# A change to a kernel

A Trainium2 kernel in raw Bass. Each change is traced through the code before it is run; then its result is given, and at the end why.

## The inputs

From the reference program:

~~~python
kernel_name = 'mk_adaln_ffn_d2_seqx_r8_3db213'
~~~

The reference program's inputs, by name, type and shape:

~~~text
x: float32 [128, 32, 256]
itok_B_0_7: int32 [128]
fside_8xS_0: float32 [8, 32]
itok_B_0_6: int32 [128]
L0_cond_weights: float32 [8, 32, 32]
L0_ffn_gate_w: float32 [8, 256]
L0_ffn_w1: float32 [8, 176, 256]
L0_ffn_w2: float32 [8, 256, 176]
L0_ffn_w3: float32 [8, 176, 256]
L0_ffn_sw1: float32 [352, 256]
L0_ffn_sw2: float32 [256, 352]
L0_ffn_sw3: float32 [352, 256]
L1_cond_W: float32 [256, 256]
L1_cond_A: float32 [8, 16, 256]
L1_cond_Bm: float32 [8, 256, 16]
L1_cond_scalings: float32 [8]
L1_ffn_w_gating: float32 [2, 256, 1024]
L1_ffn_w_linear: float32 [1024, 256]
~~~

## The kernel

This version passes the check below. Parts that the changes do not touch are left out, as marked.

~~~python
from contextlib import ExitStack
import numpy as np
import concourse.bass as bass
from concourse import mybir
F32 = mybir.dt.float32
F32R = mybir.dt.float32r
BF16 = mybir.dt.bfloat16
F8 = mybir.dt.float8e4
I32 = mybir.dt.int32
ALU = mybir.AluOpType
ACT = mybir.ActivationFunctionType
AX = mybir.AxisListType
P = 128
BATCH, CH, D = 128, 32, 256
TOK = BATCH * CH
TILES = TOK // P
GT = 4
GTOK = GT * P
GROUPS = TILES // GT
BPT = P // CH
E, INNER = 8, 176
SHARED = 2 * INNER
HALF = INNER // 2
SC = 118
SCH = [(0, SC), (SC, SC), (2 * SC, SHARED - 2 * SC)]
KC = D // P
HID = 1024
HC = HID // P
# ... lines 29 to 40 stand in the diff
    sin_t = slots_in.rearrange("(i j p) f -> i p j f", j=2, p=P)
    sout_t = slots_out.rearrange("(i j p) f -> i p j f", j=2, p=P)
    sin_z = slots_in.rearrange("(p a) f -> p (a f)", p=P)
    ctx = ExitStack()
    with ctx:
        base = [(nc.sbuf_base + 63) // 64 * 64]
        def at(name, shape, dt, place=None):
            place = base if place is None else place
            size = int(np.prod(shape[1:])) * mybir.dt.size(dt)
            t = nc.alloc_sbuf_tensor_at(name, shape, dt, offset=place[0])
            place[0] += (size + 63) // 64 * 64
            return t
        def sem(name):
            return ctx.enter_context(nc.semaphore(name))
        def psum(name, shape, dt=F32):
            return ctx.enter_context(nc.psum_tensor(name, shape, dt))
        cst = at("cst", [P, C_COLS], F32)
# ... lines 58 to 60 left out
        prob = at("prob", [P, 2, TILES], F32)
        slot = at("slot", [P, 2, TILES], I32)
        amask = at("amask", [P, BATCH], F32)
        tword = at("tword", [1, QUADS], I32)
        w13h = at("w13h", [P, E, KC * SHARED], F32R)
        w13l = at("w13l", [P, E, KC * SHARED], F32R)
        w2h = at("w2h", [HALF, E, 2 * D], F32R)
        w2l = at("w2l", [HALF, E, 2 * D], F32R)
# ... lines 69 to 122 stand in the diff
        hsf = at("hsf", [SC, 2, GTOK], F32, ps_)
        hsh = at("hsh", [SC, 3, GTOK], F32R, ps_)
# ... lines 125 to 130 stand in the diff
        wlst = at("wlst", [P, HC * D], F32, pr)
        pr[0] = max(pr[0], xt_at)
# ... lines 133 to 141 left out
        pc = [after_rings]
        l1h = at("l1h", [P, 4, D], F32R, pc)
# ... lines 144 to 150 stand in the diff
        xm = at("xm", [P, 2, GT, D], F32, q)
        xmh = at("xmh", [P, KC, GTOK], F32R, q)
# ... lines 153 to 163 left out
        assert q[0] <= after_routed
        bank = [psum(f"bank{i}", [P, 512]) for i in range(8)]
        S = {}
        def s(name):
# ... lines 168 to 175 stand in the diff
                     "xr_T xr_hi xr_split up_done silr_ready hr_ready hr_T hr_hi hr_split y_done y_kept "
                     "l1_in l1_hi l1_ready y_stored "
                     "comb_a comb_done xm_T xm_hi xm_split xa_done xa_m xa_hi xa_split H_done h8_ready "
# ... lines 179 to 184 stand in the diff
        o_out = [sem(f"o_out{k}") for k in range(2)]
        ident = cst[:, C_ID:C_ID + P]
        block = ctx.enter_context(nc.Block())
        @block.sync
# ... lines 189 to 195 stand in the diff
                    sp.dma_start(gatew[:, :, :], gate).then_inc(s("gate_in"), 16)
                    sp.dma_start(scl[:, :], scal).then_inc(s("gate_in"), 16)
                if g == 2:
                    sp.dma_start(swst[:, :], sw13).then_inc(s("sw_in"), 16)
                    sp.dma_start(sw2st[:, :], sw2).then_inc(s("sw_in"), 16)
# ... lines 201 to 212 stand in the diff
                sp.wait_ge(s("xs_T"), i)
                sp.dma_start(xs[:, :, :], xt[:, bass.ds(i * GT, GT), :]).then_inc(s("xs_in"), 16)
                sp.wait_ge(s("rw_split"), i)
                sp.dma_start(rw13st[:, :], rw13[:, bass.ds(i, 1), :].rearrange("p a f -> p (a f)")).then_inc(s("rw_in"), 16)
                sp.dma_start(rw2st[:, :], rw2[:, bass.ds(i, 1), :].rearrange("p a f -> p (a f)")).then_inc(s("rw_in"), 16)
            sp.wait_ge(s("scattered"), 16 * 2 * TILES)
# ... lines 219 to 227 left out
            with sp.Fori(1, PAIRS // 2 - 1) as half:
                i = half * 2
                for k in range(2):
                    sp.wait_ge(s("xr_T"), i + k + 1)
                    sp.dma_start(xg[:, k], sin_t[bass.ds(i + k + 2, 1)].rearrange("a p j f -> p (a j) f")).then_inc(xg_in[k], 16)
                    sp.wait_ge(s("y_kept"), i + k - 1)
                    sp.dma_start(sout_t[bass.ds(i + k - 2, 1)].rearrange("a p j f -> p (a j) f"), yr[:, k].rearrange("p (j f) -> p j f", j=2)).then_inc(y_out[k], 16)
# ... lines 235 to 239 left out
            sp.sem_inc(s("y_stored"), 1)
            with sp.Fori(0, GROUPS // 2) as half:
                i = half * 2
                for k in range(2):
                    sp.wait_ge(s("fin_ready"), (i + k) * 2 + 2)
                    sp.dma_start(out_t[bass.ds(i + k, 1)].rearrange("a p j f -> p (a j) f"), fin[:, k]).then_inc(o_out[k], 16)
            for k in range(2):
                sp.wait_ge(o_out[k], 16 * GROUPS // 2)
        @block.gpsimd
        def _(pool):
# ... lines 250 to 262 stand in the diff
                                            in_=xt[:, t, :], in_offset=None).then_inc(s("scattered"), 16)
            pool.wait_ge(s("y_stored"), 1)
            def gather(g):
                if g >= 2:
                    pool.wait_ge(s("comb_done"), (g - 1) * GT)
                for j in range(GT):
                    for k, buf in enumerate((ga, gb)):
                        pool.indirect_dma_start(out=buf[:, g % 2, j, :], out_offset=None, in_=slots_out,
                                                in_offset=bass.IndirectOffsetOnAxis(slot[:, k, g * GT + j:g * GT + j + 1], 0)
# ... lines 272 to 286 left out
                if g + 2 < GROUPS:
                    gather(g + 2)
# ... lines 289 to 311 stand in the diff
                    act.wait_ge(s("u_done"), i * 3)
                for c in range(KC):
                    act.activation(xsh[:, c, :], bank[4 + c][:, :], ACT.Copy).then_inc(s("xs_hi"), 1)
            def shared_act(i, first=False):
                for c, (_, rows) in enumerate(SCH):
# ... lines 317 to 320 left out
                    act.activation(sil[0:rows, b, :], bank[b][0:rows, :], ACT.Silu).then_inc(s("sil_ready"), 1)
# ... lines 322 to 324 left out
                    act.activation(hsh[0:rows, c, :], hsf[0:rows, b, :], ACT.Copy).then_inc(s("hh_ready"), 1)
            def routed_weight_hi(i):
# ... lines 327 to 337 stand in the diff
                shared_x_hi(i + 1)
                routed_weight_hi(i)
# ... lines 340 to 356 left out
            act.wait_ge(s("scattered"), 16 * 2 * TILES)
# ... lines 358 to 417 left out
        def _(dve):
            def stand(g, col):
                if not isinstance(g, int):
                    dve.tensor_copy(spare[:, col:col + 1], cst[:, 0:1])
            links = [0]
            def link(ins):
                links[0] += 1
                ins.then_inc(s("c_link"), 1)
# ... lines 426 to 459 stand in the diff
                for h in range(2):
                    dve.wait_ge(s("T_done"), i * 2 + h + 1)
                    dve.tensor_copy(xtT[:, 2 * h:2 * h + 2].rearrange("p a b c -> p (a b c)"),
                                    bank[3 + h][:, :]).then_inc(s("xtT_ready"), 1)
            def keep_logits(i):
# ... lines 465 to 548 stand in the diff
                                      ALU.mult).then_inc(s("h_ready"), 1)
                    dve.wait_ge(s("hh_ready"), i * 3 + c + 1)
                    dve.tensor_tensor(hsl[0:rows, c, :], hsf[0:rows, b, :], hsh[0:rows, c, :].bitcast(F32),
                                      ALU.subtract).then_inc(s("hs_split"), 1)
            def add_shared(i):
                for h in range(2):
                    dve.wait_ge(s("z_done"), i * 2 + h + 1)
                    rows = xres[:, bass.ds(i * GT + 2 * h, 2), :].rearrange("p a b -> p (a b)")
                    dve.tensor_tensor(rows, rows, bank[6 + h][:, :], ALU.add).then_inc(s("z_added"), 1)
            def routed_weight_lo(i):
                dve.wait_ge(s("rw_hi"), i + 1)
                for st, hi, lo in ((rw13st, w13h, w13l), (rw2st, w2h, w2l)):
# ... lines 561 to 568 stand in the diff
                add_shared(i)
            shared_mul(GROUPS - 1)
            routed_weight_lo(GROUPS - 1)
            add_shared(GROUPS - 1)
            def routed_x_lo(i, k):
                dve.wait_ge(s("xr_hi"), i + 1)
                dve.tensor_tensor(xgl[:, k, :], bank[2 + k][:, :], xgh[:, k, :].bitcast(F32),
                                  ALU.subtract).then_inc(s("xr_split"), 1)
            def routed_mul(i):
                for j in range(2):
                    dve.wait_ge(s("silr_ready"), 2 * i + j + 1)
                    dve.tensor_tensor(hr[:, j, :], silr[:, j, :], bank[j][:, INNER:2 * INNER],
                                      ALU.mult).then_inc(s("hr_ready"), 1)
            def routed_h_lo(i):
                dve.wait_ge(s("hr_hi"), i + 1)
                dve.tensor_tensor(hrl[:, :], bank[4][0:HALF, :], hrh[:, :].bitcast(F32),
                                  ALU.subtract).then_inc(s("hr_split"), 1)
# ... lines 586 to 689 left out
        def _(pe):
            def stand(g, bk):
                if not isinstance(g, int):
                    pe.matmul(bank[bk][0:32, 0:2], onesc[:, 0:32], onesc[:, 0:2], start=True, stop=True)
            def three(dst, ah, al, bh, bl, first, last):
# ... lines 695 to 721 stand in the diff
                        pe.wait_ge(s("xtT_ready"), i * 2)
# ... lines 723 to 729 stand in the diff
                pe.wait_ge(s("xtT_ready"), i * 2 + 2)
                if not first:
                    pe.wait_ge(s("logit_kept"), i)
                for j in range(GT):
                    for c in range(KC):
# ... lines 735 to 766 stand in the diff
                    pe.wait_ge(s("xs_split"), i * KC)
                for c in range(KC):
                    for j in range(GT):
                        ins = pe.transpose(bank[4 + c][:, j * P:(j + 1) * P], xs[:, j, c * P:(c + 1) * P], ident)
                ins.then_inc(s("xs_T"), 1)
            def shared_up(i, first=False):
                pe.wait_ge(s("xs_split"), (i + 1) * KC)
                for c, (r0, rows) in enumerate(SCH):
                    for bk, off, done in ((c % 2, 0, "g_done"), (2 + c % 2, SHARED, "u_done")):
                        if c >= 2 or not first:
                            pe.wait_ge(s("sil_ready" if bk < 2 else "h_ready"), i * 3 + (c - 1 if c >= 2 else 0))
                        for k in range(KC):
                            col = off + r0
                            ins = three(bank[bk][0:rows, :], sw13h[:, k, col:col + rows], sw13l[:, k, col:col + rows],
# ... lines 781 to 788 stand in the diff
                        ins = three(bank[6 + j // 2][:, (j % 2) * D:(j % 2 + 1) * D],
                                    hsh[0:rows, c, j * P:(j + 1) * P], hsl[0:rows, c, j * P:(j + 1) * P],
                                    sw2h[0:rows, c, :], sw2l[0:rows, c, :], c == 0 and j % 2 == 0, c == 2)
                        if c == 2 and j % 2 == 1:
                            ins.then_inc(s("z_done"), 1)
            shared_T(0, True)
# ... lines 795 to 800 stand in the diff
                shared_T(i + 1)
# ... lines 802 to 804 left out
            def routed_T(i, k, first=False):
# ... lines 806 to 808 left out
                for j in range(2):
                    for c in range(KC):
                        col = (j * KC + c) * P
                        ins = pe.transpose(bank[2 + k][:, col:col + P], xg[:, k, j, c * P:(c + 1) * P], ident)
                ins.then_inc(s("xr_T"), 1)
            def routed_up(i, k, experts, first=False):
# ... lines 815 to 817 left out
                for j in range(2):
                    for c in range(KC):
# ... lines 820 to 822 left out
                        ins = three(bank[j][:, 0:SHARED], xgh[:, k, x_at], xgl[:, k, x_at], wh, wl, c == 0, c == KC - 1)
                    ins.then_inc(s("up_done"), 1)
            def routed_hT(i, first=False):
# ... lines 826 to 828 left out
                for j in range(2):
                    for c in range(2):
                        col = (j * 2 + c) * P
                        ins = pe.transpose(bank[4][0:HALF, col:col + P], hr[:, j, c * HALF:(c + 1) * HALF], ident)
                ins.then_inc(s("hr_T"), 1)
            def routed_down(i, k, experts, first=False):
# ... lines 835 to 837 left out
                for j in range(2):
                    for c in range(2):
# ... lines 840 to 842 left out
                        ins = three(bank[5 + k][:, j * D:(j + 1) * D], hrh[:, h_at], hrl[:, h_at], wh, wl,
# ... lines 844 to 897 left out
            def ffn_up(g, k, c, first):
# ... lines 899 to 904 left out
                for half, bk, done in ((0, b, "gate_done"), (1, 2 + b, "up2_done")):
                    for kk in range(KC):
                        ins = pe.matmul(bank[bk][:, :], wg8[:, kk, half, c * P:(c + 1) * P], h8[:, k, kk, :],
                                        start=(kk == 0), stop=(kk == KC - 1))
                    ins.then_inc(s(done), 1)
            def ffn_down(g, first):
# ... lines 911 to 914 left out
                for j in range(GT):
                    for c in range(HC):
                        ins = pe.matmul(bank[6 + j // 2][:, (j % 2) * D:(j % 2 + 1) * D], act8[:, c, j * P:(j + 1) * P],
# ... lines 918 to 935 left out
            with pe.Fori(0, GROUPS // 2 - 1) as half:
                for k in range(2):
                    ffn(half * 2 + 1 + k, 1 - k)
            ffn(GROUPS - 1, 1, last=True)
def _constants():
    c = np.zeros((P, C_COLS), np.float32)
# ... lines 942 to 951 stand in the diff
    c[:, C_J:C_PACK] = np.arange(SLOT_TILES)
    c[:, C_PACK:] = E ** (np.arange(SLOT_TILES) % 4)
    return c
def _by_partition(a, parts=P):
    k = a.shape[-2] // parts
    a = a.reshape(*a.shape[:-2], k, parts, a.shape[-1])
    return np.moveaxis(a, -2, 0)
def kernel(x, itok_B_0_7, fside_8xS_0, itok_B_0_6, L0_cond_weights, L0_ffn_gate_w, L0_ffn_w1, L0_ffn_w2, L0_ffn_w3,
# ... lines 960 to 965 left out
    for c, (r0, rows) in enumerate(SCH):
        sw2[c, :rows] = L0_ffn_sw2.T[r0:r0 + rows]
    table = np.concatenate([L0_cond_weights.reshape(E * CH, CH), fside_8xS_0.reshape(E * CH, 1), np.zeros((E * CH, 1), f)], 1)
    l1w = np.stack([L1_cond_W.T[:P], L1_cond_W.T[P:],
                    np.concatenate([L1_cond_A.reshape(P, D).T[:P], L1_cond_A.reshape(P, D).T[P:]], 1),
                    L1_cond_Bm.transpose(0, 2, 1).reshape(P, D)], 1)
# ... lines 972 to 978 stand in the diff
        "sw2": sw2.transpose(1, 0, 2).reshape(SC, -1),
        "rw13": _by_partition(np.concatenate([L0_ffn_w1, L0_ffn_w3], 1).transpose(0, 2, 1)).reshape(P, E, -1),
        "rw2": _by_partition(L0_ffn_w2.transpose(0, 2, 1), HALF).reshape(HALF, E, -1),
        "l1w": l1w,
        "scal": np.repeat(L1_cond_scalings, 16).reshape(P, 1),
        "wgate": _by_partition(L1_ffn_w_gating).transpose(0, 2, 1, 3).reshape(P, -1),
# ... lines 985 to 993 left out
    slots_in = nc.dram_tensor("slots_in", (SLOT_TILES * P, D), F32).ap()
# ... lines 995 to 998 left out
~~~

## The check

Each version is built for the chip and then run in the instruction-level simulator with its race detector on. The run must end, and the outputs must be finite and agree with the reference within bounds. A version can fail by a data race, a semaphore race, a deadlock, NaN or inf, wrong values, a read of memory that it has not written, or a refusal by the build. The simulator fills memory that was never written with NaN and refuses most reads of bytes that still belong to an earlier tile. The race detector takes semaphore waits and drains, with what follows from them, as order. Queue order serves between TensorE's matmuls and transposes, except in the row-tile case below; on another engine it does not order a compute instruction's write after an earlier compute instruction's read, whatever the distance. It also counts as data races, when nothing orders them, two engines on one PSUM bank and 32-partition quadrant, reads included; two matmuls from different row tiles of one tiling mode into one bank and quadrant; and two Pool instructions in which different Q7 cores both read or both write the same 16 partitions, the cores being counted from each operand's start partition. A wait on an engine's compute instruction covers its earlier compute instructions. Most reads of SBUF or PSUM bytes last written under another tensor's name are refused, padding included.

## Change 1, to the kernel above

~~~diff
--- before.py
+++ after.py
@@ -29,12 +29,13 @@
 SLOT_TILES = 2 * TILES + E
 PAIRS = SLOT_TILES // 2
 QUADS = SLOT_TILES // 4
-ZCOLS = SLOT_TILES * D // 4
+ZCOLS = SLOT_TILES * D // GROUPS
 TROW = 34
-C_ID, C_LOW, C_CH, C_BLK, C_N0, C_N1, C_N16, C_DESC, C_EXCL, C_J = 0, 128, 256, 288, 292, 293, 294, 296, 304, 368
+C_ID, C_LOW, C_BLK, C_CH, C_N16, C_DESC, C_EXCL, C_J = 0, 128, 256, 260, 261, 264, 272, 336
 C_PACK = C_J + SLOT_TILES
 C_COLS = C_PACK + SLOT_TILES
 FP8_MAX = 240.0
+COND = ((0, 1), (2, 6))
 def adaln_ffn(nc, ids, consts, table, x, gate, sw13, sw2, rw13, rw2, l1w, scal, wgate, wlin, out, slots_in, slots_out):
     x_t = x.rearrange("(g j p) f -> g p j f", j=GT, p=P)
     out_t = out.rearrange("(g j p) f -> g p j f", j=GT, p=P)
@@ -69,54 +70,29 @@
         after_routed = base[0]
         xt_at = base[0]
         xt = at("xt", [P, TILES, D], F32)
-        sw13h = at("sw13h", [P, KC, 2 * SHARED], F32R)
-        sw13l = at("sw13l", [P, KC, 2 * SHARED], F32R)
-        sw2h = at("sw2h", [SC, 3, D], F32R)
-        sw2l = at("sw2l", [SC, 3, D], F32R)
         ring_at = base[0]
+        top_at = (nc.sbuf_usable_end - 8 * (KC * 2 * SHARED + 3 * D)) // 64 * 64
+        top = [top_at]
+        sw13h = at("sw13h", [P, KC, 2 * SHARED], F32R, top)
+        sw13l = at("sw13l", [P, KC, 2 * SHARED], F32R, top)
+        sw2h = at("sw2h", [SC, 3, D], F32R, top)
+        sw2l = at("sw2l", [SC, 3, D], F32R, top)
         pa = [ring_at]
         zero = at("zero", [P, ZCOLS], F32, [after_routed - 8 * (KC * SHARED * E + 2 * D * E)])
         idi = at("idi", [P, 2, BATCH], I32, pa)
         idf = at("idf", [P, 2, BATCH], F32, pa)
-        eqs = at("eqs", [P, 2, BATCH], F32, pa)
-        tab = at("tab", [P, 2, TROW], F32, pa)
-        tabh = at("tabh", [P, 2, TROW], F32R, pa)
-        tabl = at("tabl", [P, 2, TROW], F32R, pa)
+        sel = at("sel", [P, TILES, BPT], F32, pa)
+        subj = at("subj", [P, TILES], F32, pa)
+        rowi = at("rowi", [P, TILES], I32, pa)
+        wrow = at("wrow", [P, TILES, TROW], F32, pa)
         gatew = at("gatew", [P, KC, E], F32, pa)
         scl = at("scl", [P, 1], F32, pa)
-        oneh = at("oneh", [P, 2, GT * BPT, CH], F32R, pa)
         bd = at("bd", [P, GT, BPT, CH], F32, pa)
-        biasc = at("biasc", [P, GT], F32, pa)
-        xtr = at("xtr", [P, GT, D], F32, pa)
+        xtr = at("xtr", [P, 2, GT, D], F32, pa)
         xtT = at("xtT", [P, GT, KC, P], F32, pa)
-        lowb = at("lowb", [P, P], BF16, pa)
-        onesb = at("onesb", [P, P], BF16, pa)
         swst = at("swst", [P, KC * 2 * SHARED], F32, pa)
         sw2st = at("sw2st", [SC, 3 * D], F32, pa)
-        logit = at("logit", [P, TILES, E], F32, pa)
-        r1 = at("r1", [P, TILES, E], F32, pa)
-        r2 = at("r2", [P, TILES, E], F32, pa)
-        r3 = at("r3", [P, TILES, E], F32, pa)
-        oh1 = at("oh1", [P, TILES, E], F32, pa)
-        oh2 = at("oh2", [P, TILES, E], F32, pa)
-        ohb = at("ohb", [P, TILES, E], BF16, pa)
-        cntb = at("cntb", [P, E], BF16, pa)
-        s1 = at("s1", [P, TILES], F32, pa)
-        s2 = at("s2", [P, TILES], F32, pa)
-        s3 = at("s3", [P, 2, TILES], F32, pa)
-        n1 = at("n1", [P, E], I32, pa)
-        n2 = at("n2", [P, E], I32, pa)
-        nt = at("nt", [P, E], F32, pa)
-        nn = at("nn", [P, E, E], F32, pa)
-        start = at("start", [P, E], F32, pa)
-        end = at("end", [P, E], F32, pa)
-        te1 = at("te1", [1, SLOT_TILES, E], F32, pa)
-        te2 = at("te2", [1, SLOT_TILES], F32, pa)
-        te3 = at("te3", [1, SLOT_TILES], F32, pa)
-        quad = at("quad", [1, QUADS], F32, pa)
-        two = at("two", [1, QUADS], F32, pa)
         ps_ = [ring_at]
-        xs = at("xs", [P, GT, D], F32, ps_)
         xsh = at("xsh", [P, KC, GTOK], F32R, ps_)
         xsl = at("xsl", [P, KC, GTOK], F32R, ps_)
         sil = at("sil", [SC, 2, GTOK], F32, ps_)
@@ -125,6 +101,35 @@
         hsl = at("hsl", [SC, 3, GTOK], F32R, ps_)
         rw13st = at("rw13st", [P, KC * SHARED], F32, ps_)
         rw2st = at("rw2st", [HALF, 2 * D], F32, ps_)
+        assert pa[0] <= ps_[0]
+        xs = at("xs", [P, GT, D], F32, ps_)
+        pq = [ps_[0]]
+        lowb = at("lowb", [P, P], BF16, pq)
+        onesb = at("onesb", [P, P], BF16, pq)
+        logit = at("logit", [P, TILES, E], F32, pq)
+        te_at = [pq[0]]
+        r1 = at("r1", [P, TILES, E], F32, pq)
+        r2 = at("r2", [P, TILES, E], F32, pq)
+        r3 = at("r3", [P, TILES, E], F32, pq)
+        oh1 = at("oh1", [P, TILES, E], F32, pq)
+        oh2 = at("oh2", [P, TILES, E], F32, pq)
+        ohb = at("ohb", [P, TILES, E], BF16, pq)
+        cntb = at("cntb", [P, E], BF16, pq)
+        s1 = at("s1", [P, TILES], F32, pq)
+        s2 = at("s2", [P, TILES], F32, pq)
+        s3 = at("s3", [P, 2, TILES], F32, pq)
+        n1 = at("n1", [P, E], I32, pq)
+        n2 = at("n2", [P, E], I32, pq)
+        nt = at("nt", [P, E], F32, pq)
+        nn = at("nn", [P, E, E], F32, pq)
+        start = at("start", [P, E], F32, pq)
+        end = at("end", [P, E], F32, pq)
+        te1 = at("te1", [1, SLOT_TILES, E], F32, te_at)
+        te2 = at("te2", [1, SLOT_TILES], F32, te_at)
+        te3 = at("te3", [1, SLOT_TILES], F32, te_at)
+        quad = at("quad", [1, QUADS], F32, te_at)
+        two = at("two", [1, QUADS], F32, te_at)
+        assert pq[0] <= top_at, (pq[0], top_at)
         pr = [xt_at]
         l1st = at("l1st", [P, 4, D], F32, pr)
         wgst = at("wgst", [P, KC * 2 * HID], F32, pr)
@@ -144,7 +149,7 @@
         l1l = at("l1l", [P, 4, D], F32R, pc)
         wg8 = at("wg8", [P, KC, 2, HID], F8, pc)
         wl8 = at("wl8", [P, HC, D], F8, pc)
-        assert max(pa[0], ps_[0], pc[0], base[0]) <= nc.sbuf_usable_end, (pa[0], ps_[0], pc[0], nc.sbuf_usable_end)
+        assert pc[0] <= top_at, (pc[0], top_at)
         q = [after_routed - 8 * (KC * SHARED * E + 2 * D * E)]
         ga = at("ga", [P, 2, GT, D], F32, q)
         gb = at("gb", [P, 2, GT, D], F32, q)
@@ -168,8 +173,8 @@
             if name not in S:
                 S[name] = sem(name)
             return S[name]
-        for name in ("ids_in const_in table_in gate_in sw_in x_ready zeroed c_link c_prep oneh_ready wg_ready bd_ready "
-                     "cond_done xt_ready xt_kept T_done xtT_ready logit_psum logit_kept "
+        for name in ("ids_in const_in gate_in sw_in x_ready rows_ready zeroed c_link c_prep rowi_ready bd_ready "
+                     "cond_done xt_ready T_done xtT_ready logit_psum logit_kept "
                      "m_sub m_exp r_ob r_rank r_link r_slots r_expert sw_hi sw_split scattered "
                      "xs_in xs_T xs_hi xs_split g_done u_done sil_ready h_ready hh_ready hs_split z_done z_added "
                      "rw_in rw_hi rw_split "
@@ -179,6 +184,8 @@
                      "gate_done up2_done gel_ready ff1_ready act_ready act8_ready down_done ob_ready fin_ready").split():
             s(name)
         x_in = [sem(f"x_in{g}") for g in range(GROUPS)]
+        w_in = [sem(f"w_in{g}") for g in range(GROUPS)]
+        xt_kept = [sem(f"xt_kept{k}") for k in range(2)]
         xg_in = [sem(f"xg_in{k}") for k in range(2)]
         y_out = [sem(f"y_out{k}") for k in range(2)]
         yg_in = [sem(f"yg_in{k}") for k in range(2)]
@@ -189,7 +196,6 @@
         def _(sp):
             sp.dma_start(cst[:, :], consts).then_inc(s("const_in"), 16)
             sp.dma_start(idi[:, :, :], ids.partition_broadcast(P)).then_inc(s("ids_in"), 16)
-            sp.dma_start(tab[:, :, :], table).then_inc(s("table_in"), 16)
             for g in range(GROUPS):
                 sp.dma_start(xres[:, g * GT:(g + 1) * GT, :], x_t[g]).then_inc(x_in[g], 16)
                 if g == 0:
@@ -201,12 +207,17 @@
             for g in range(GROUPS):
                 sp.wait_ge(x_in[g], 16)
                 sp.sem_inc(s("x_ready"), 1)
-            with sp.Fori(0, GROUPS) as i:
-                sp.wait_ge(s("xt_ready"), i * GT + GT)
-                sp.dma_start(xt[:, bass.ds(i * GT, GT), :], xtr[:, :, :]).then_inc(s("xt_kept"), 16)
-            sp.wait_ge(s("xt_kept"), 16 * GROUPS)
-            sp.wait_ge(s("r_expert"), 1)
+            sp.wait_ge(s("c_prep"), 3)
+            with sp.Fori(0, GROUPS // 2) as half:
+                for k in range(2):
+                    i = half * 2 + k
+                    sp.wait_ge(s("xt_ready"), i * GT + GT)
+                    sp.dma_start(xt[:, bass.ds(i * GT, GT), :], xtr[:, k]).then_inc(xt_kept[k], 16)
+                    sp.dma_start(sin_z[:, bass.ds(i * ZCOLS, ZCOLS)], zero[:, :]).then_inc(s("zeroed"), 16)
+            for k in range(2):
+                sp.wait_ge(xt_kept[k], 16 * GROUPS // 2)
             sp.dma_start(xs[:, :, :], xt[:, 0:GT, :]).then_inc(s("xs_in"), 16)
+            sp.wait_ge(s("sw_split"), 1)
             sp.dma_start(rw13st[:, :], rw13[:, 0, :]).then_inc(s("rw_in"), 16)
             sp.dma_start(rw2st[:, :], rw2[:, 0, :]).then_inc(s("rw_in"), 16)
             with sp.Fori(1, GROUPS) as i:
@@ -250,13 +261,20 @@
             pool.memset(onesc[:, :], 1.0).then_inc(s("c_prep"), 1)
             pool.memset(onesb[:, :], 1.0).then_inc(s("c_prep"), 1)
             pool.memset(zero[:, :], 0.0).then_inc(s("c_prep"), 1)
-            pool.wait_ge(s("c_prep"), 3)
-            pool.wait_ge(s("x_ready"), GROUPS)
-            for a in range(4):
-                pool.dma_start(sin_z[:, a * ZCOLS:(a + 1) * ZCOLS], zero[:, :]).then_inc(s("zeroed"), 16)
-            pool.wait_ge(s("zeroed"), 16 * 4)
+            pool.wait_ge(s("rowi_ready"), 1)
+            for g in range(GROUPS):
+                for t in range(g * GT, (g + 1) * GT):
+                    pool.indirect_dma_start(out=wrow[:, t, :], out_offset=None, in_=table,
+                                            in_offset=bass.IndirectOffsetOnAxis(rowi[:, t:t + 1], 0)).then_inc(w_in[g], 16)
+                if g >= 1:
+                    pool.wait_ge(w_in[g - 1], 16 * GT)
+                    pool.sem_inc(s("rows_ready"), 1)
+            pool.wait_ge(w_in[GROUPS - 1], 16 * GT)
+            pool.sem_inc(s("rows_ready"), 1)
             pool.wait_ge(s("r_slots"), 1)
-            pool.wait_ge(s("xt_kept"), 16 * GROUPS)
+            pool.wait_ge(s("zeroed"), 16 * GROUPS)
+            for k in range(2):
+                pool.wait_ge(xt_kept[k], 16 * GROUPS // 2)
             for t in range(TILES):
                 for k in range(2):
                     pool.indirect_dma_start(out=slots_in, out_offset=bass.IndirectOffsetOnAxis(slot[:, k, t:t + 1], 0),
@@ -289,23 +307,23 @@
             final(GROUPS - 1)
         @block.scalar
         def _(act):
-            def conditioned(i, first=False):
-                act.wait_ge(s("bd_ready"), i + 1)
-                if not first:
-                    act.wait_ge(s("xt_kept"), i * 16)
-                    act.wait_ge(s("T_done"), i * 2)
+            def conditioned(i, k):
+                if not isinstance(i, int) or i >= 2:
+                    act.wait_ge(xt_kept[k], i * 8 - 8 * k)
+                    act.wait_ge(s("T_done"), i * 2 - 2)
                 for j in range(GT):
                     act.wait_ge(s("cond_done"), i * GT + j // 2 * 2 + 2)
-                    act.activation(xtr[:, j, :], bank[j // 2][:, (j % 2) * D:(j % 2 + 1) * D], ACT.Identity,
-                                   bias=biasc[:, j:j + 1]).then_inc(s("xt_ready"), 1)
-            conditioned(0, True)
-            with act.Fori(1, GROUPS) as i:
-                conditioned(i)
+                    act.activation(xtr[:, k, j, :], bank[COND[k][j // 2]][:, (j % 2) * D:(j % 2 + 1) * D], ACT.Identity,
+                                   bias=wrow[:, bass.ds(i * GT + j, 1), CH:CH + 1].rearrange("p a b -> p (a b)")
+                                   ).then_inc(s("xt_ready"), 1)
+            conditioned(0, 0)
+            conditioned(1, 1)
             act.wait_ge(s("sw_in"), 32)
             act.activation(sw13h[:, :, :].rearrange("p a b -> p (a b)"), swst[:, :], ACT.Copy)
             act.activation(sw2h[:, :, :].rearrange("p a b -> p (a b)"), sw2st[:, :], ACT.Copy).then_inc(s("sw_hi"), 1)
-            act.wait_ge(s("m_sub"), 1)
-            act.activation(r2[:, :, :], r1[:, :, :], ACT.Exp).then_inc(s("m_exp"), 1)
+            with act.Fori(1, GROUPS // 2) as half:
+                for k in range(2):
+                    conditioned(half * 2 + k, k)
             def shared_x_hi(i, first=False):
                 act.wait_ge(s("xs_T"), i + 1)
                 if not first:
@@ -327,11 +345,12 @@
                 act.wait_ge(s("rw_in"), (i + 1) * 32)
                 act.activation(w13h[:, bass.ds(i, 1), :].rearrange("p a f -> p (a f)"), rw13st[:, :], ACT.Copy)
                 act.activation(w2h[:, bass.ds(i, 1), :].rearrange("p a f -> p (a f)"), rw2st[:, :], ACT.Copy).then_inc(s("rw_hi"), 1)
-            act.wait_ge(s("r_expert"), 1)
-            act.wait_ge(s("zeroed"), 16 * 4)
             shared_x_hi(0, True)
+            act.wait_ge(s("m_sub"), 1)
+            act.activation(r2[:, :, :], r1[:, :, :], ACT.Exp).then_inc(s("m_exp"), 1)
             shared_act(0, True)
             shared_x_hi(1)
+            act.wait_ge(s("zeroed"), 16 * GROUPS)
             routed_weight_hi(0)
             with act.Fori(1, GROUPS - 1) as i:
                 shared_act(i)
@@ -426,34 +445,23 @@
                 dve.wait_ge(s("c_link"), links[0])
             dve.wait_ge(s("ids_in"), 16)
             dve.wait_ge(s("const_in"), 16)
+            link(dve.tensor_copy(idf[:, :, :], idi[:, :, :]))
+            link(dve.tensor_tensor(sel[:, :, :], idf[:, 0, :].rearrange("p (t b) -> p t b", b=BPT),
+                                   cst[:, C_BLK:C_BLK + BPT].unsqueeze(1).broadcast_to([P, TILES, BPT]), ALU.mult))
+            link(dve.tensor_reduce(subj[:, :], sel[:, :, :], AX.X, ALU.add))
+            dve.tensor_scalar(rowi[:, :], subj[:, :], float(CH), cst[:, C_CH:C_CH + 1], ALU.mult, ALU.add
+                              ).then_inc(s("rowi_ready"), 1)
             dve.tensor_copy(lowb[:, :], cst[:, C_LOW:C_LOW + P])
-            link(dve.tensor_copy(idf[:, :, :], idi[:, :, :]))
-            for c in range(2):
-                dve.tensor_scalar(eqs[:, c, :], idf[:, 0, :], cst[:, C_N0 + c:C_N0 + c + 1], None, ALU.is_equal)
-            dve.wait_ge(s("table_in"), 16)
-            link(dve.tensor_copy(tabh[:, :, :], tab[:, :, :]))
-            link(dve.tensor_tensor(tabl[:, :, :], tab[:, :, :], tabh[:, :, :].bitcast(F32), ALU.subtract))
-            def one_hot(i, first=False):
-                if not first:
-                    dve.wait_ge(s("wg_ready"), i)
-                nb = GT * BPT
-                for c in range(2):
-                    ins = dve.tensor_tensor(
-                        oneh[:, c], eqs[:, c, bass.ds(i * nb, nb)].unsqueeze(2).broadcast_to([P, nb, CH]),
-                        cst[:, C_CH:C_CH + CH].unsqueeze(1).broadcast_to([P, nb, CH]), ALU.mult)
-                ins.then_inc(s("oneh_ready"), 1)
-            def block_diagonal(i, first=False):
-                dve.wait_ge(s("wg_ready"), i + 1)
-                if not first:
+            def block_diagonal(i):
+                if isinstance(i, int) and i == 0:
+                    dve.wait_ge(w_in[0], 16 * GT)
+                else:
+                    dve.wait_ge(s("rows_ready"), i + 1)
                     dve.wait_ge(s("cond_done"), i * GT)
-                rows = bank[2][:, 0:GT * TROW].rearrange("p (j c) -> p j c", j=GT)
-                for j in range(GT):
-                    dve.tensor_tensor(
-                        bd[:, j], rows[:, j, 0:CH].unsqueeze(1).broadcast_to([P, BPT, CH]),
-                        cst[:, C_BLK:C_BLK + BPT].unsqueeze(2).broadcast_to([P, BPT, CH]), ALU.mult)
-                if not first:
-                    dve.wait_ge(s("xt_ready"), i * GT)
-                dve.tensor_copy(biasc[:, :], rows[:, :, CH]).then_inc(s("bd_ready"), 1)
+                dve.tensor_tensor(
+                    bd[:, :, :, :], wrow[:, bass.ds(i * GT, GT), 0:CH].unsqueeze(2).broadcast_to([P, GT, BPT, CH]),
+                    cst[:, C_BLK:C_BLK + BPT].unsqueeze(1).unsqueeze(3).broadcast_to([P, GT, BPT, CH]), ALU.mult
+                    ).then_inc(s("bd_ready"), 1)
             def keep_xT(i, first=False):
                 if not first:
                     dve.wait_ge(s("logit_psum"), i)
@@ -465,84 +473,35 @@
                 dve.wait_ge(s("logit_psum"), i + 1)
                 dve.tensor_copy(logit[:, bass.ds(i * GT, GT), :].rearrange("p a b -> p (a b)"),
                                 bank[5][:, 0:GT * E]).then_inc(s("logit_kept"), 1)
-            one_hot(0, True)
-            block_diagonal(0, True)
-            one_hot(1)
+            def keep_xT_logits(i):
+                keep_xT(i)
+                keep_logits(i - 1)
+            block_diagonal(0)
             block_diagonal(1)
-            keep_xT(0, True)
-            with dve.Fori(1, GROUPS - 1) as i:
-                one_hot(i + 1)
-                block_diagonal(i + 1)
-                keep_logits(i - 1)
-                keep_xT(i)
-            keep_logits(GROUPS - 2)
-            keep_xT(GROUPS - 1)
             dve.wait_ge(s("gate_in"), 32)
             dve.tensor_scalar(amask[:, :], idf[:, 1, :], cst[:, C_N16:C_N16 + 1], scl[:, 0:1], ALU.is_equal, ALU.mult)
-            keep_logits(GROUPS - 1)
-            def over_e(v):
-                return v.unsqueeze(2).broadcast_to([P, TILES, E])
-            desc = cst[:, C_DESC:C_DESC + E].unsqueeze(1).broadcast_to([P, TILES, E])
-            dve.wait_ge(s("logit_kept"), GROUPS)
-            link(dve.tensor_reduce(s1[:, :], logit[:, :, :], AX.X, ALU.max))
-            dve.tensor_tensor(r1[:, :, :], logit[:, :, :], over_e(s1[:, :]), ALU.subtract).then_inc(s("m_sub"), 1)
+            block_diagonal(2)
+            keep_xT(0, True)
             dve.wait_ge(s("sw_in"), 32)
             dve.wait_ge(s("sw_hi"), 1)
             dve.tensor_tensor(sw13l[:, :, :].rearrange("p a b -> p (a b)"), swst[:, :],
                               sw13h[:, :, :].bitcast(F32).rearrange("p a b -> p (a b)"), ALU.subtract)
             dve.tensor_tensor(sw2l[:, :, :].rearrange("p a b -> p (a b)"), sw2st[:, :],
                               sw2h[:, :, :].bitcast(F32).rearrange("p a b -> p (a b)"), ALU.subtract).then_inc(s("sw_split"), 1)
-            dve.wait_ge(s("m_exp"), 1)
-            link(dve.tensor_reduce(s2[:, :], r2[:, :, :], AX.X, ALU.add))
-            link(dve.reciprocal(s1[:, :], s2[:, :]))
-            link(dve.tensor_tensor(r3[:, :, :], r2[:, :, :], over_e(s1[:, :]), ALU.mult))
-            def pick(scores, hot, top, tmp, near):
-                link(dve.tensor_reduce(top, scores, AX.X, ALU.max))
-                link(dve.tensor_tensor(tmp, scores, over_e(top), ALU.is_equal))
-                link(dve.tensor_tensor(tmp, tmp, desc, ALU.mult))
-                link(dve.tensor_reduce(near, tmp, AX.X, ALU.max))
-                link(dve.tensor_tensor(hot, tmp, over_e(near), ALU.is_equal))
-            pick(r3[:, :, :], oh1[:, :, :], prob[:, 0, :], r1[:, :, :], s1[:, :])
-            link(dve.scalar_tensor_tensor(r2[:, :, :], oh1[:, :, :], -2.0, r3[:, :, :], ALU.mult, ALU.add))
-            pick(r2[:, :, :], oh2[:, :, :], prob[:, 1, :], r1[:, :, :], s1[:, :])
-            link(dve.tensor_tensor(ohb[:, :, :], oh1[:, :, :], oh2[:, :, :], ALU.add))
-            with nc.allow_low_precision("counts up to 32 are exact in bfloat16"):
-                dve.tensor_reduce(cntb[:, :], ohb[:, :, :].rearrange("p t e -> p e t"), AX.X, ALU.add).then_inc(s("r_ob"), 1)
-            dve.wait_ge(s("r_rank"), 1)
-            link(dve.tensor_scalar(n1[:, :], bank[7][:, 0:E], float(P - 1), None, ALU.add))
-            link(dve.tensor_scalar(n2[:, :], n1[:, :], 7, None, ALU.arith_shift_right))
-            link(dve.tensor_copy(nt[:, :], n2[:, :]))
-            link(dve.tensor_tensor(nn[:, :, :], nt[:, :].unsqueeze(1).broadcast_to([P, E, E]),
-                                   cst[:, C_EXCL:C_EXCL + E * E].rearrange("p (a b) -> p a b", a=E), ALU.mult))
-            link(dve.tensor_reduce(start[:, :], nn[:, :, :], AX.X, ALU.add))
-            dve.tensor_tensor(end[:, :], start[:, :], nt[:, :], ALU.add)
-            link(dve.scalar_tensor_tensor(r3[:, :, :], start[:, :].unsqueeze(1).broadcast_to([P, TILES, E]), float(P),
-                                          bank[6][:, 0:TILES * E].rearrange("p (t e) -> p t e", t=TILES), ALU.mult, ALU.add))
-            dve.tensor_tensor(r1[:, :, :], r3[:, :, :], oh1[:, :, :], ALU.mult)
-            link(dve.tensor_tensor(r2[:, :, :], r3[:, :, :], oh2[:, :, :], ALU.mult))
-            dve.tensor_reduce(s3[:, 0, :], r1[:, :, :], AX.X, ALU.add)
-            link(dve.tensor_reduce(s3[:, 1, :], r2[:, :, :], AX.X, ALU.add))
-            link(dve.tensor_copy(slot[:, :, :], s3[:, :, :]))
-            dve.sem_inc(s("r_slots"), 1)
-            link(dve.tensor_tensor(te1[:, :, :], cst[0:1, C_J:C_J + SLOT_TILES].unsqueeze(2).broadcast_to([1, SLOT_TILES, E]),
-                                   end[0:1, :].unsqueeze(1).broadcast_to([1, SLOT_TILES, E]), ALU.is_ge))
-            link(dve.tensor_reduce(te2[:, :], te1[:, :, :], AX.X, ALU.add))
-            link(dve.tensor_scalar(te3[:, :], te2[:, :], float(E - 1), None, ALU.min))
-            link(dve.tensor_tensor(te2[:, :], te3[:, :], cst[0:1, C_PACK:C_PACK + SLOT_TILES], ALU.mult))
-            link(dve.tensor_reduce(quad[:, :], te2[:, :].rearrange("p (q m) -> p q m", m=4), AX.X, ALU.add))
-            link(dve.tensor_reduce(two[:, :], te2[:, :].rearrange("p (q m) -> p q m", m=4)[:, :, 0:2], AX.X, ALU.add))
-            dve.tensor_copy(tword[:, QUADS - 1:QUADS], quad[:, QUADS - 1:QUADS])
-            link(dve.scalar_tensor_tensor(tword[:, 0:QUADS - 1], two[:, 1:QUADS], float(E ** 4), quad[:, 0:QUADS - 1],
-                                          ALU.mult, ALU.add))
-            dve.sem_inc(s("r_expert"), 1)
+            with dve.Fori(1, GROUPS - 2) as i:
+                block_diagonal(i + 2)
+                keep_xT_logits(i)
+            for i in range(GROUPS - 2, GROUPS):
+                keep_xT_logits(i)
+            keep_logits(GROUPS - 1)
             def shared_x_lo(i):
                 for c in range(KC):
                     dve.wait_ge(s("xs_hi"), i * KC + c + 1)
                     dve.tensor_tensor(xsl[:, c, :], bank[4 + c][:, :], xsh[:, c, :].bitcast(F32),
                                       ALU.subtract).then_inc(s("xs_split"), 1)
-            def shared_mul(i):
-                for c, (_, rows) in enumerate(SCH):
-                    b = c % 2
+            def shared_mul(i, chunks=range(3)):
+                for c in chunks:
+                    rows, b = SCH[c][1], c % 2
                     dve.wait_ge(s("sil_ready"), i * 3 + c + 1)
                     dve.wait_ge(s("u_done"), i * 3 + c + 1)
                     dve.tensor_tensor(hsf[0:rows, b, :], sil[0:rows, b, :], bank[2 + b][0:rows, :],
@@ -561,8 +520,63 @@
                     ins = dve.tensor_tensor(lo[:, bass.ds(i, 1), :].rearrange("p a f -> p (a f)"), st[:, :],
                                             hi[:, bass.ds(i, 1), :].bitcast(F32).rearrange("p a f -> p (a f)"), ALU.subtract)
                 ins.then_inc(s("rw_split"), 1)
+            def over_e(v):
+                return v.unsqueeze(2).broadcast_to([P, TILES, E])
+            desc = cst[:, C_DESC:C_DESC + E].unsqueeze(1).broadcast_to([P, TILES, E])
+            dve.wait_ge(s("logit_kept"), GROUPS)
+            link(dve.tensor_reduce(s1[:, :], logit[:, :, :], AX.X, ALU.max))
+            dve.tensor_tensor(r1[:, :, :], logit[:, :, :], over_e(s1[:, :]), ALU.subtract).then_inc(s("m_sub"), 1)
             shared_x_lo(0)
-            with dve.Fori(0, GROUPS - 1) as i:
+            dve.wait_ge(s("m_exp"), 1)
+            link(dve.tensor_reduce(s2[:, :], r2[:, :, :], AX.X, ALU.add))
+            link(dve.reciprocal(s1[:, :], s2[:, :]))
+            link(dve.tensor_tensor(r3[:, :, :], r2[:, :, :], over_e(s1[:, :]), ALU.mult))
+            def pick(scores, hot, top, tmp, near):
+                link(dve.tensor_reduce(top, scores, AX.X, ALU.max))
+                link(dve.tensor_tensor(tmp, scores, over_e(top), ALU.is_equal))
+                link(dve.tensor_tensor(tmp, tmp, desc, ALU.mult))
+                link(dve.tensor_reduce(near, tmp, AX.X, ALU.max))
+                link(dve.tensor_tensor(hot, tmp, over_e(near), ALU.is_equal))
+            pick(r3[:, :, :], oh1[:, :, :], prob[:, 0, :], r1[:, :, :], s1[:, :])
+            shared_mul(0, [0])
+            link(dve.scalar_tensor_tensor(r2[:, :, :], oh1[:, :, :], -2.0, r3[:, :, :], ALU.mult, ALU.add))
+            pick(r2[:, :, :], oh2[:, :, :], prob[:, 1, :], r1[:, :, :], s1[:, :])
+            shared_mul(0, [1])
+            link(dve.tensor_tensor(ohb[:, :, :], oh1[:, :, :], oh2[:, :, :], ALU.add))
+            with nc.allow_low_precision("counts up to 32 are exact in bfloat16"):
+                dve.tensor_reduce(cntb[:, :], ohb[:, :, :].rearrange("p t e -> p e t"), AX.X, ALU.add).then_inc(s("r_ob"), 1)
+            shared_mul(0, [2])
+            shared_x_lo(1)
+            dve.wait_ge(s("r_rank"), 1)
+            link(dve.tensor_scalar(n1[:, :], bank[7][:, 0:E], float(P - 1), None, ALU.add))
+            link(dve.tensor_scalar(n2[:, :], n1[:, :], 7, None, ALU.arith_shift_right))
+            link(dve.tensor_copy(nt[:, :], n2[:, :]))
+            link(dve.tensor_tensor(nn[:, :, :], nt[:, :].unsqueeze(1).broadcast_to([P, E, E]),
+                                   cst[:, C_EXCL:C_EXCL + E * E].rearrange("p (a b) -> p a b", a=E), ALU.mult))
+            link(dve.tensor_reduce(start[:, :], nn[:, :, :], AX.X, ALU.add))
+            dve.tensor_tensor(end[:, :], start[:, :], nt[:, :], ALU.add)
+            link(dve.scalar_tensor_tensor(r3[:, :, :], start[:, :].unsqueeze(1).broadcast_to([P, TILES, E]), float(P),
+                                          bank[6][:, 0:TILES * E].rearrange("p (t e) -> p t e", t=TILES), ALU.mult, ALU.add))
+            dve.tensor_tensor(r1[:, :, :], r3[:, :, :], oh1[:, :, :], ALU.mult)
+            link(dve.tensor_tensor(r2[:, :, :], r3[:, :, :], oh2[:, :, :], ALU.mult))
+            dve.tensor_reduce(s3[:, 0, :], r1[:, :, :], AX.X, ALU.add)
+            link(dve.tensor_reduce(s3[:, 1, :], r2[:, :, :], AX.X, ALU.add))
+            link(dve.tensor_copy(slot[:, :, :], s3[:, :, :]))
+            dve.sem_inc(s("r_slots"), 1)
+            routed_weight_lo(0)
+            add_shared(0)
+            link(dve.tensor_tensor(te1[:, :, :], cst[0:1, C_J:C_J + SLOT_TILES].unsqueeze(2).broadcast_to([1, SLOT_TILES, E]),
+                                   end[0:1, :].unsqueeze(1).broadcast_to([1, SLOT_TILES, E]), ALU.is_ge))
+            link(dve.tensor_reduce(te2[:, :], te1[:, :, :], AX.X, ALU.add))
+            link(dve.tensor_scalar(te3[:, :], te2[:, :], float(E - 1), None, ALU.min))
+            link(dve.tensor_tensor(te2[:, :], te3[:, :], cst[0:1, C_PACK:C_PACK + SLOT_TILES], ALU.mult))
+            link(dve.tensor_reduce(quad[:, :], te2[:, :].rearrange("p (q m) -> p q m", m=4), AX.X, ALU.add))
+            link(dve.tensor_reduce(two[:, :], te2[:, :].rearrange("p (q m) -> p q m", m=4)[:, :, 0:2], AX.X, ALU.add))
+            dve.tensor_copy(tword[:, QUADS - 1:QUADS], quad[:, QUADS - 1:QUADS])
+            link(dve.scalar_tensor_tensor(tword[:, 0:QUADS - 1], two[:, 1:QUADS], float(E ** 4), quad[:, 0:QUADS - 1],
+                                          ALU.mult, ALU.add))
+            dve.sem_inc(s("r_expert"), 1)
+            with dve.Fori(1, GROUPS - 1) as i:
                 shared_mul(i)
                 shared_x_lo(i + 1)
                 routed_weight_lo(i)
@@ -695,27 +709,16 @@
                 pe.matmul(dst, al, bh, start=first, stop=False, skip_group_check=True)
                 pe.matmul(dst, ah, bl, start=False, stop=False, skip_group_check=True)
                 return pe.matmul(dst, ah, bh, start=False, stop=last, skip_group_check=True)
-            def rows_of_table(i, first=False):
-                pe.wait_ge(s("oneh_ready"), i + 1)
-                if not first:
-                    pe.wait_ge(s("bd_ready"), i)
-                for j in range(GT):
-                    dst = bank[2][:, j * TROW:(j + 1) * TROW]
-                    for c in range(2):
-                        hot = oneh[:, c, j * BPT:(j + 1) * BPT, :].rearrange("p a b -> p (a b)")
-                        pe.matmul(dst, hot, tabh[:, c, :], start=(c == 0), stop=False, skip_group_check=True)
-                        ins = pe.matmul(dst, hot, tabl[:, c, :], start=False, stop=(c == 1), skip_group_check=True)
-                ins.then_inc(s("wg_ready"), 1)
-            def condition(i, first=False):
+            def condition(i, k):
                 pe.wait_ge(s("bd_ready"), i + 1)
                 pe.wait_ge(s("x_ready"), i + 1)
-                if not first:
-                    pe.wait_ge(s("xt_ready"), i * GT)
+                if not isinstance(i, int) or i >= 2:
+                    pe.wait_ge(s("xt_ready"), i * GT - GT)
                 for j in range(GT):
-                    pe.matmul(bank[j // 2][:, (j % 2) * D:(j % 2 + 1) * D], bd[:, j].rearrange("p a b -> p (a b)"),
+                    pe.matmul(bank[COND[k][j // 2]][:, (j % 2) * D:(j % 2 + 1) * D], bd[:, j].rearrange("p a b -> p (a b)"),
                               xres[:, bass.ds(i * GT + j, 1), :].rearrange("p a b -> p (a b)"),
                               start=True, stop=True).then_inc(s("cond_done"), 1)
-            def transpose_xt(i, first=False):
+            def transpose_xt(i, k, first=False):
                 for h in range(2):
                     pe.wait_ge(s("xt_ready"), i * GT + 2 * h + 2)
                     if not first:
@@ -723,7 +726,7 @@
                     for j in range(2 * h, 2 * h + 2):
                         for c in range(KC):
                             col = ((j - 2 * h) * KC + c) * P
-                            ins = pe.transpose(bank[3 + h][:, col:col + P], xtr[:, j, c * P:(c + 1) * P], ident)
+                            ins = pe.transpose(bank[3 + h][:, col:col + P], xtr[:, k, j, c * P:(c + 1) * P], ident)
                     ins.then_inc(s("T_done"), 1)
             def router(i, first=False):
                 pe.wait_ge(s("gate_in"), 32)
@@ -735,32 +738,32 @@
                         ins = pe.matmul(bank[5][:, j * E:(j + 1) * E], xtT[:, j, c, :], gatew[:, c, :],
                                         start=(c == 0), stop=(c == KC - 1), skip_group_check=True)
                 ins.then_inc(s("logit_psum"), 1)
-            pe.wait_ge(s("c_link"), 3)
-            rows_of_table(0, True)
-            condition(0, True)
-            rows_of_table(1)
-            transpose_xt(0, True)
-            condition(1)
+            condition(0, 0)
+            condition(1, 1)
+            transpose_xt(0, 0, True)
+            condition(2, 0)
+            transpose_xt(1, 1)
             router(0, True)
-            rows_of_table(2)
-            transpose_xt(1)
-            with pe.Fori(2, GROUPS - 1) as i:
-                condition(i)
+            with pe.Fori(1, GROUPS // 2 - 1) as half:
+                for k in range(2):
+                    i = half * 2 + k
+                    condition(i + 1, 1 - k)
+                    transpose_xt(i, k)
+                    router(i - 1)
+            condition(GROUPS - 1, 1)
+            for i in range(GROUPS - 2, GROUPS):
+                transpose_xt(i, i % 2)
                 router(i - 1)
-                rows_of_table(i + 1)
-                transpose_xt(i)
-            condition(GROUPS - 1)
-            router(GROUPS - 2)
-            transpose_xt(GROUPS - 1)
             router(GROUPS - 1)
-            pe.wait_ge(s("r_ob"), 1)
-            hot = ohb[:, :, :].rearrange("p t e -> p (t e)")
-            pe.matmul(bank[6][:, 0:TILES * E], lowb[:, :], hot, start=True, stop=False, skip_group_check=True)
-            pe.wait_ge(s("c_prep"), 3)
-            for d in range(1, TILES):
-                pe.matmul(bank[6][:, d * E:TILES * E], onesb[:, :], hot[:, 0:(TILES - d) * E],
-                          start=False, stop=(d == TILES - 1), skip_group_check=True)
-            pe.matmul(bank[7][:, 0:E], onesb[:, :], cntb[:, :], start=True, stop=True).then_inc(s("r_rank"), 1)
+            def ranks():
+                pe.wait_ge(s("r_ob"), 1)
+                hot = ohb[:, :, :].rearrange("p t e -> p (t e)")
+                pe.matmul(bank[6][:, 0:TILES * E], lowb[:, :], hot, start=True, stop=False, skip_group_check=True)
+                pe.wait_ge(s("c_prep"), 3)
+                for d in range(1, TILES):
+                    pe.matmul(bank[6][:, d * E:TILES * E], onesb[:, :], hot[:, 0:(TILES - d) * E],
+                              start=False, stop=(d == TILES - 1), skip_group_check=True)
+                pe.matmul(bank[7][:, 0:E], onesb[:, :], cntb[:, :], start=True, stop=True).then_inc(s("r_rank"), 1)
             def shared_T(i, first=False):
                 pe.wait_ge(s("xs_in"), (i + 1) * 16)
                 if not first:
@@ -781,8 +784,7 @@
                                         xsh[:, k, :], xsl[:, k, :], k == 0, k == KC - 1)
                         ins.then_inc(s(done), 1)
             def shared_down(i, first=False):
-                if not first:
-                    pe.wait_ge(s("z_added"), i * 2)
+                pe.wait_ge(s("r_slots"), 1) if first else pe.wait_ge(s("z_added"), i * 2)
                 for c, (_, rows) in enumerate(SCH):
                     pe.wait_ge(s("hs_split"), i * 3 + c + 1)
                     for j in range(GT):
@@ -795,6 +797,7 @@
             pe.wait_ge(s("sw_split"), 1)
             shared_up(0, True)
             shared_T(1)
+            ranks()
             shared_down(0, True)
             with pe.Fori(1, GROUPS - 1) as i:
                 shared_up(i)
@@ -942,10 +945,8 @@
     p = np.arange(P)
     c[:, C_ID:C_ID + P] = np.eye(P)
     c[:, C_LOW:C_LOW + P] = p[:, None] < p[None, :]
-    c[:, C_CH:C_CH + CH] = (p % CH)[:, None] == np.arange(CH)[None]
     c[:, C_BLK:C_BLK + BPT] = (p // CH)[:, None] == np.arange(BPT)[None]
-    c[:, C_N0] = p // CH
-    c[:, C_N1] = p // CH + BPT
+    c[:, C_CH] = p % CH
     c[:, C_N16] = p // 16
     c[:, C_DESC:C_DESC + E] = E - np.arange(E)
     c[:, C_EXCL:C_EXCL + E * E] = (np.arange(E)[None, :] < np.arange(E)[:, None]).reshape(1, -1)
@@ -972,7 +973,7 @@
     ins = {
         "ids": np.stack([itok_B_0_7, itok_B_0_6]),
         "consts": _constants(),
-        "table": table.reshape(2, P, TROW).transpose(1, 0, 2),
+        "table": table,
         "x": x.reshape(TOK, D),
         "gate": _by_partition(L0_ffn_gate_w.T),
         "sw13": _by_partition(np.concatenate([L0_ffn_sw1, L0_ffn_sw3], 0).T).reshape(P, -1),
~~~

### Trace

1. The diff, hunk by hunk.
 - Constants: `ZCOLS` goes from 4608 to 2304 columns. `C_CH` becomes one column. `COND = ((0, 1), (2, 6))` is new.
 - Allocation: the `sw13*`/`sw2*` tiles move to `top_at`. `sel`, `subj`, `rowi`, `wrow` and a doubled `xtr` enter `pa`. `xs` moves behind the `ps_` ring. The routing tiles move to `pq`, with the `te*` tiles laid over `r1`..`oh1`.
 - Semaphores: `w_in`, `xt_kept[2]`, `rows_ready` and `rowi_ready` are new.
 - SP: `xtr` stores alternate by `k` and zero stores are issued there. The `r_expert` wait goes and a `sw_split` wait comes.
 - Pool: row gathers replace the one-hot path.
 - ACT: `conditioned(i, k)` is double-buffered and the `Exp` moves.
 - DVE: row index, one-instruction `block_diagonal`, reordered loop, and routing interleaved with the shared FFN.
 - PE: `condition(i, k)`, reordered loop, `ranks()` moved after `shared_T(1)`, and `shared_down(0)` waits on `r_slots`.
 - Host: constants and a flat table.

2. Space and overlays. `pa` sums to 30336 bytes and `ps_` before `xs` to 33536, so `assert pa[0] <= ps_[0]` holds. `xs` ends at 37632 and `pq` at 45952, counted from `ring_at`. The top block is 5632 * 2 + 3072 * 2 = 17408 bytes, which equals 8 * (1408 + 768). Old need past `xt` was 17408 + 38784 = 56192, and the new one is 45952 + 17408 = 63360. That is 7168 more, less 128 saved in `cst`. The bytes ahead of `xt` include omitted lines and `sbuf_base`, so the total cannot be formed; the printed tiles alone do not exceed the limit.

3. Do the `te*` overlays hurt? `te1` covers 39168..41472 (`r1`, `r2`, the head of `r3`), and `two` touches `oh1`. Their last readers are the two products and the two reductions into `s3`, followed by a `link`, whose wait covers earlier DVE instructions. `end` at 45888 lies clear. Closed.

4. Are the gathered rows ready? `rowi` is written by DVE with `rowi_ready`, which Pool awaits. Four gathers per group put 64 on `w_in[g]`. At g = 1, Pool waits `w_in[0]` for 64 and raises `rows_ready` to 1; after the loop it reaches 8. `block_diagonal(2)` needs 3, which means `w_in[2]` is full. ACT reads `wrow` as bias after `cond_done`, which follows `bd_ready`, hence the gathers. The index is 32 * subject + p % 32, because `sel` keeps the batch p // 32 of each tile. Values are right.

5. Does the `xtr` ring hold? For i = 2, k = 0, ACT waits `xt_kept[0]` for 16 and `T_done` for 2. For i = 3, k = 1, it waits 24 - 8 = 16 and 4. For i = 7, k = 1, it waits 48 and 12. Each is the full store of the prior use and both transposes of group i - 2. Stores on one `xt_kept[k]` never overlap in flight, since the next needs ACT to have passed that wait. PE `condition(i)` waits `xt_ready` for 4i - 4, covering group i - 2, the last user of the same banks. The doubling closes.

6. Zero stores: 8 * 2304 = 18432 columns, all of `sin_z`. SP waits `c_prep` for 3. Pool waits `zeroed` for 128 before scattering, and ACT waits 128 before `routed_weight_hi(0)` overwrites the shared bytes of `w13h`.

7. Overlays in the ring. `xsh` covers `idf` and part of `wrow`. ACT writes it after `xs_T`, which follows `xs_in`, then both `xt_kept` totals, then `xt_ready` = 32, then `bd_ready` = 8, so the readers (`amask`, the gathers, the biases) are done. `rw13st` covers `sw2st`, and SP waits `sw_split` first.

8. Could the reordered loops deadlock? DVE i = 1 does `block_diagonal(3)` (`cond_done` 12 from `condition(2)`), `keep_xT(1)` (`logit_psum` 1 from `router(0)`, `T_done` 4) and `keep_logits(0)`. PE has run conditions 0 to 2, T(0), T(1) and `router(0)`; then `condition(3)` needs `bd_ready` 4, T(2) needs `xtT_ready` 4, and `router(1)` needs `logit_kept` 1. At DVE i = 5, `block_diagonal(7)` needs `cond_done` 28 from `condition(6)`, already issued. In the tail, T(7) needs `xtT_ready` 14 from `keep_xT(6)`, which needs `router(5)`. Progress throughout. Later, `ranks()` needs `r_ob`, which follows `shared_mul` of chunks 0 and 1, both fed by `shared_up(0)`. No cycle.

9. The removed PE block took a wait with it: `pe.wait_ge(s("r_ob"), 1)` used to stand between `router(GROUPS - 1)` and `shared_T(0, True)`. Who now protects banks 4 and 5? `shared_T` writes `bank[4 + c]`, so bank 4 and then bank 5 on all 128 partitions, waiting only on `xs_in` for 16; with `first` true the `xs_split` wait is skipped.

10. Bank 4: its last reader is `keep_xT(7)`, and `router(7)` waited `xtT_ready` for 16, so that read is done.

11. Bank 5: its last reader is DVE `keep_logits(7)`, which waits `logit_psum` for 8 and copies `bank[5][:, 0:GT * E]`, raising `logit_kept` to 8. `router(7)` itself waited only `logit_kept` for 7. After it PE passes to `shared_T(0, True)`. Does `xs_in` carry the order? SP issues that load after `xt_kept` reaches 64 for each k; these follow `xt_ready` = 32, from ACT after `condition(7)`. That chain lies before `router(7)` and contains no `logit_kept` = 8. The DVE wait on `logit_kept` for `GROUPS` orders DVE only.

12. So the four c = 1 transposes into bank 5 and the DVE copy of group 7's logits both follow `router(7)`, with nothing between them. The PSUM page of the Trainium skill says a TensorE write against a VectorE read in one bank and quadrant collides even at different columns; here columns 0 to 31 are the same bytes. Before the change, `r_ob` lay after `keep_logits(7)` in the DVE chain and closed this.

13. Remaining banks: `shared_up(0)` writes 0 to 3 after the ACT and DVE reads covered by `xt_ready` and `xtT_ready`. `ranks()` uses 6 and 7 after `r_ob`, and `shared_down(0)` waits `r_slots`, after DVE has read both. `sw13l` is awaited through `sw_split`.

14. Weighing: data flow, rings and progress close. One pair is unordered on every schedule: the PE transpose into bank 5 against the DVE read of the last logits. Clobbered logits would be a consequence that the detector precedes. The forecast is a data race, with the unseen space total as the smaller risk.

Verdict before the run: it fails with a data race (chance of passing: 6 in 100).

### Result

The version failed with a data race.

~~~text
PsumBankConflict: PSUM bank conflict (core 0): DVE READ(bank5) and the earlier PE WRITE(bank5) both use PSUM bank 5, partitions 0-31, and nothing orders them: the earlier instruction is PE instruction #168 and engine DVE is only synchronized with PE instructions through #160.
Prior Instruction I-2629 :  PE Matmult out=[dt.float32@bank5_set+384:[[512, 128], [1, 128]]] in=[dt.float32@cst_49_set:[[480, 128], [1, 128]], dt.float32@xs_88_set+896:[[1024, 128], [1, 128]]] start_tensor_calc=True stop_tensor_calc=True is_transpose=True tile_size=(128, 128) tile_position=(0, 0)  update:S[xs_T]++1
Current Instruction I-1540 : DVE TensorCopy wait:S[logit_psum]>=8 out=[dt.float32@logit_91_set+224:[[256, 128], [1, 32]]] in=[dt.float32@bank5_set:[[512, 128], [1, 32]]]  update:S[logit_kept]++1
~~~

## Trying a fix

Steps 11 and 12 found it: PE #168 is the last transpose of `shared_T(0, True)`, at column 384 of bank 5; #160, the last of `router(7)`, is all that `logit_psum` 8 covers. PE has to await `logit_kept` 8, the copy's own increment, before that call.

~~~diff
--- before.py
+++ after.py
@@ -794,4 +794,5 @@
                         if c == 2 and j % 2 == 1:
                             ins.then_inc(s("z_done"), 1)
+            pe.wait_ge(s("logit_kept"), GROUPS)
             shared_T(0, True)
             pe.wait_ge(s("sw_split"), 1)
~~~

`logit_kept` reaches 8 only when `keep_logits(7)` has read bank 5, so the transposes then follow the read. No deadlock arises: that copy needs only `logit_psum` 8 from `router(7)`, which PE has already issued. The wait adds no increment, so no count moves, and the build reached the simulator, so the space assertions hold. What remains is a later fault that this stop hid, in the interleaved routing or in left-out lines; the printed ring overlays and banks close. Chance of passing: 84 in 100.

The patched version passed the check.

The run confirms that awaiting the last copy ends the conflict, and that no later printed step deadlocks or races in the simulator; the patched version was not run on a chip. It is a cure with a little more order than needed: only the c = 1 transposes write bank 5, yet the bank 4 ones now wait too. A wait inside `shared_T`, before c = 1 of the first call, would be narrower.

## Why change 1 failed

The PSUM page of the Trainium skill decides: two engines on one bank and quadrant need an order between them, reads included. Before the change PE's `r_ob` wait stood ahead of `shared_T(0, True)`, and SP's `r_expert` wait ahead of the first `xs` load put `xs_in` after the copy as well. On a chip, by that page, an overlap raises an error and spoils reads; transposes landing first overwrite the logits.

The trace in hindsight. The forecast was right, and steps 9, 11 and 12 decided it; they hold.

Step 2 left the space total open because lines ahead of `xt` are left out. The failing run settles that: the build accepted the layout and the simulator started. The patched version keeps the whole change and passes, so in the simulator the gathers, the `xtr` ring, the overlays and the wait order of steps 3 to 8 raise no failure.

To carry over. When a block of an engine's work is moved later, or a wait is dropped, list the semaphore waits that no longer stand before what follows. For each PSUM bank and quadrant touched by what now comes earlier, find the wait, direct or through another engine, that covers the last access to it by another engine, read or write.
